# Transformer layer with layer norm, relative-position attention and an 18-expert mixture

A Trainium2 kernel in raw Bass for eight cores, and a series of changes to it. Each change is traced through the code, then its result is given.

Five engine programs run in one `nc.Block`, and counted semaphores order everything between them. The first phase walks eight slabs of 512 tokens: vector and scalar normalise a slab, tensor projects it, and sync stores K, Q and V to HBM, while squared norms and edge terms build a per-query bias row in `ebf`. The second phase walks 32 groups (a head pair and 512 queries) of 32 key chunks each: tensor writes scores into the `SP` banks, scalar takes the exponential into the four-deep `pch` ring, and tensor accumulates the values in `OA` and `OB`. Vector copies these out, divides by the sums from the ones columns and adds the result into `x_own`. The last phase applies the second norm, routing and 18 experts to two token halves, with `v_epf`, `v_var2`, `s_rs2` and `v_ac` tying scalar and vector together.

## The inputs

The reference program's inputs, by name, type and shape, before any split over the cores:

~~~text
L0_attn_x: float32 [4, 4096, 1024]
L0_attn_Wqkv: float32 [3072, 1024]
L0_attn_bqkv: float32 [3072]
L0_attn_Wr: float32 [257, 64]
L0_attn_br: float32 [257]
L0_ffn_shared_up: float32 [2, 512, 1024]
L0_ffn_shared_down: float32 [2, 1024, 512]
L0_ffn_routed_up: float32 [16, 512, 1024]
L0_ffn_routed_down: float32 [16, 1024, 512]
L0_ffn_router_w: float32 [16, 1024]
~~~

## The kernel

This version passes the check below. Parts that the changes do not touch are left out, as marked.

~~~python
import contextlib
import numpy as np
import ml_dtypes
import concourse.bass as bass
import concourse.mybir as mybir
from concourse.bass_utils import run_bass_kernel_spmd
F32 = mybir.dt.float32
BF16 = mybir.dt.bfloat16
AF = mybir.ActivationFunctionType
ALU = mybir.AluOpType
AX = mybir.AxisListType
BF = ml_dtypes.bfloat16
H, HD, D, S, NQ = 16, 64, 1024, 4096, 2048
NKC, NQT, NE, ED = 32, 16, 18, 512
NG = 32
EPS = 1e-5
MSLACK = 24.0
VR, VL, VO, VB = 0, 1, 2, 3
def band_piece(kc, qt):
    p = (kc if kc != 31 else -1) - qt + 1
    return p if 0 <= p < 3 else None
def band_steps(g):
    return (26, 27, 28, 29, 30, 31) if g == 0 else (12, 13, 14, 20, 22, 30)
def kc_at(c):
    q4, i, band = 4 * (c // NKC % 4), c % NKC, band_steps(c // NKC)
    if i in band:
        return (q4 - 1 + band.index(i)) % NKC
    return (q4 + 5 + i - sum(b < i for b in band)) % NKC
def rp_step(g, j):
    return (3 * j if g == 0 else 12 + 3 * j if g == 1 else (g - 1) * NKC + (14, 17, 21, 24)[j])
def score_banks():
    qk, rp, had, k = {}, {}, [None] * 3, 0
    for c in range(NG * NKC):
        n = 3 if c < (NG - 1) * NKC else 2
        k = k % n
        qk[c] = (k, had[k])
        had[k] = ("exp", c)
        k += 1
        for g in (0, c // NKC + 1):
            for j in range(4):
                if g < NG and rp_step(g, j) == c:
                    k = k % n
                    rp[g, j] = (k, had[k])
# ... lines 44 to 46 left out
def up_at(th, e, i):
    if e < 2:
        return th * 144 + i // 4 * 8 + e * 4 + i % 4
    return th * 144 + e * 8 + i
def down_at(th, e, i):
    if e < 2:
        return th * 288 + i // 8 * 16 + e * 8 + i % 8
    return th * 288 + e * 16 + i
def q_spans(qblk, kc):
    out = []
    for j in range(4):
        qt = qblk * 4 + j
        if band_piece(kc, qt) is not None:
            v = VB
        elif kc >= 16:
            v = VO
        else:
            v = VR if kc > qt else VL
        if out and out[-1][2] == v:
            out[-1][1] = j + 1
# ... lines 67 to 69 left out
def build_program():
    nc = bass.Bass("TRN2", target_bir_lowering=False)
    es = contextlib.ExitStack()
    din = lambda n, s, dt=F32: nc.dram_tensor(n, s, dt, kind="ExternalInput")
# ... lines 74 to 85 left out
    out_d = nc.dram_tensor("out", [D, NQ], F32, kind="ExternalOutput")
    k_hbm = nc.dram_tensor("k_hbm", [8, 128, S], BF16)
    q_hbm = nc.dram_tensor("q_hbm", [8, 128, NQ], BF16)
    v_hbm = nc.dram_tensor("v_hbm", [NKC, 128, D], BF16)
    e_hbm = nc.dram_tensor("e_hbm", [2, 64, NQ], BF16)
    gate_hbm = nc.dram_tensor("gate_hbm", [2, 16, 1024], BF16)
    rp_hbm = nc.dram_tensor("rp_hbm", [2, 8, 128, 512], BF16)
    sbt = lambda n, s, dt: es.enter_context(nc.sbuf_tensor(n, s, dt))
# ... lines 94 to 116 left out
    X_B = bass.AP(x_own, 0, [[16384, 128], [1, 16384]]).bitcast(BF16)
# ... lines 118 to 141 left out
    ROW_F = bass.AP(rowbf, 0, [[2048, 128], [1, 2048]]).bitcast(F32)
# ... lines 143 to 155 left out
    MX, SM = route[:, 512:520], route[:, 520:528]
# ... lines 157 to 161 left out
    SP = [es.enter_context(nc.psum_tensor("SP0", [128, 1024], F32)),
          es.enter_context(nc.psum_tensor("SP1", [128, 1024], F32))]
    OA = es.enter_context(nc.psum_tensor("OA", [128, 512], F32))
    OB = es.enter_context(nc.psum_tensor("OB", [128, 512], F32))
    SP.append(es.enter_context(nc.psum_tensor("SP2", [128, 1024], F32)))
    PP = [SP[2][:, 0:512], SP[2][:, 512:1024]]
    qk_bank, rp_bank, st_had = score_banks()
    OO = [OA, OB]
    VP = SP[0]
    UP = [SP[0][:, 0:512], SP[0][:, 512:1024]]
    DN = [SP[1][:, 0:512], SP[1][:, 512:1024], OA[:, :], OB[:, :]]
    NRM = SP[1][0:64, 0:512]
    EDP = SP[1][0:64, 512:1024]
    def sems(names):
        return [es.enter_context(nc.semaphore(n)) for n in names.split()]
# ... lines 177 to 188 left out
    d_v = sems("d_v0 d_v1")
    d_va = sems("d_va0 d_va1 d_va2")
    d_q = sems("d_q0 d_q1")
    d_er = sems("d_er0 d_er1")
    d_pos = sems("d_pos0 d_pos1")
    d_rpw, t_rp, v_rp, v_patch = sems("d_rpw t_rp v_rp v_patch")
    t_qk, s_exp, t_pv, t_oa, v_oa, v_ob, v_epf = sems("t_qk s_exp t_pv t_oa v_oa v_ob v_epf")
    d_wrt, d_gst, d_out = sems("d_wrt d_gst d_out")
    d_gb = sems("d_gb0 d_gb1")
# ... lines 198 to 204 left out
    def sync_x(E, s_i):
        E.dma_start(out=xslab[s_i % 2].rearrange("p (c q) -> p c q", c=8),
                    in_=bass.AP(xT, s_i * 512, [[S, 128], [128 * S, 8], [1, 512]])
                    ).then_inc(d_x[s_i % 2], 16)
    def sync_q_rows(E, g):
        b, ch, q0 = g % 2, g // 4, (g % 4) * 512
        for hh in range(2):
            E.dma_start(out=qaug[b][hh][0:64, :].rearrange("p (v q) -> p v q", v=4),
                        in_=bass.AP(q_hbm, (ch * 128 + hh * 64) * NQ + q0,
                                    [[NQ, 64], [0, 4], [1, 512]])).then_inc(d_q[b], 16)
    def sync_e_store(E, blk):
        E.wait_ge(v_e, blk + 1)
        E.dma_start(out=bass.AP(e_hbm, blk * 512, [[NQ, 64], [64 * NQ, 2], [1, 512]]),
                    in_=ebf.rearrange("p (n q) -> p n q", n=2)[:, :, blk * 512:(blk + 1) * 512]
                    ).then_inc(d_e, 16)
    def sync_e_rows(E, g):
        b, ch, q0 = g % 2, g // 4, (g % 4) * 512
        E.wait_ge(d_e, 16 * min(g + 1, 4))
        for hh in range(2):
            E.dma_start(out=qaug[b][hh][64:66, :].rearrange("p (v q) -> p v q", v=4),
                        in_=bass.AP(e_hbm, (ch * 2 + hh) * NQ + q0,
                                    [[64 * NQ, 2], [16 * NQ, 4], [1, 512]])
                        ).then_inc(d_er[b], 16)
# ... lines 228 to 238 left out
    def sync_x_own(E, c):
        if c:
            E.wait_ge(d_xo, 16 * c)
        E.dma_start(out=x_own[:, c * 2048:(c + 1) * 2048],
                    in_=xT.ap()[c * 128:(c + 1) * 128, 0:2048]).then_inc(d_xo, 16)
# ... lines 244 to 252 left out
    def sync_program(E):
# ... lines 254 to 258 left out
                       (f32c[0:1, 2048:3072], bv_row.ap()),
                       (bedge[0:64, :], bedge_i.ap()),
                       (f32c[0:1, 3072:3584], brpad_i.ap())):
            E.dma_start(out=dst, in_=s).then_inc(d_const, 16)
        sync_x(E, 1)
        E.wait_ge(v_rows0, 1)
        E.dma_start(out=wraug[66:67, :], in_=rowbf[0:1, 1024:1536]).then_inc(d_br, 16)
        E.dma_start(out=wraug[67:68, :], in_=rowbf[0:1, 1536:2048]).then_inc(d_br, 16)
        E.wait_ge(v_xln, 1)
        sync_x(E, 2)
        for s_i in range(8):
            for j in range(pr_base[s_i + 1] - pr_base[s_i]):
                g = pr_base[s_i] + j
                hbm = k_hbm if j < 8 else q_hbm
                E.wait_ge(s_pr, g + 1)
                E.dma_start(out=hbm.ap()[j % 8, :, s_i * 512:(s_i + 1) * 512],
                            in_=kst[g % 4]).then_inc(d_kst[g % 4], 16)
            if s_i == 1:
                E.wait_ge(d_kst[0], 16 * 3)
                E.wait_ge(p_ones, 1)
                sync_q_rows(E, 0)
            for tc in range(4):
                kc = s_i * 4 + tc
                if s_i == 7 and tc == 2:
                    sync_e_store(E, 0)
                    sync_e_rows(E, 0)
                E.wait_ge(v_v, 2 * kc + 2)
                E.dma_start(out=v_hbm.ap()[kc], in_=vstage[kc % 2]).then_inc(d_vst[kc % 2], 16)
                if tc == 2 and s_i + 3 < 8:
                    E.wait_ge(v_xln, s_i + 2)
                    sync_x(E, s_i + 3)
        E.wait_ge(d_kst[0], 16 * 7)
        sync_q_rows(E, 1)
        sync_e_store(E, 1)
        sync_e_rows(E, 1)
        sync_pos(E, 0)
        E.wait_ge(t_v, 64)
        sync_x_own(E, 0)
        sync_e_store(E, 2)
        sync_e_store(E, 3)
        sync_pos(E, 1)
        for i in range(4):
            E.wait_ge(d_kst[i], 16 * 24)
        for g in range(1, NG - 1):
            E.wait_ge(t_qk, NKC * g)
            sync_q_rows(E, g + 1)
            sync_e_rows(E, g + 1)
            if g % 4 == 2 and g < 28:
                sync_x_own(E, g // 4 + 1)
            sync_pos(E, g + 1)
        for th in range(2):
            if th == 0:
                sync_gates(E, 0)
            for i in range(16):
                c, jp = i // 2, i % 2
                q0 = th * 1024 + jp * 512
                E.wait_ge(v_d, down_at(th, NE - 1, i) + 1)
# ... lines 316 to 319 left out
        E.wait_ge(d_out, 16 * 32)
    def gpsimd_k_load(E, ch):
        for hh in range(2):
            E.dma_start(out=kaug[ch % 2][hh][0:64, :],
                        in_=k_hbm.ap()[ch, hh * 64:(hh + 1) * 64, :]).then_inc(d_k[ch % 2], 16)
    def gpsimd_v_load(E, ch, lo, hi, sem):
        va = vaug[ch % 2].rearrange("p (k c) -> p k c", c=192)
        for hh in range(2):
            E.dma_start(out=va[:, lo:hi, hh * 128:hh * 128 + 64],
                        in_=bass.AP(v_hbm, lo * 128 * D + ch * 128 + hh * 64,
                                    [[D, 128], [128 * D, hi - lo], [1, 64]])
                        ).then_inc(sem, 16)
    def gpsimd_program(E):
# ... lines 333 to 343 left out
        E.memset(vaug[0].rearrange("p (k c) -> p k c", c=192)[:, :, 64:128], 1.0)
        E.drain().then_inc(p_ones, 1)
        E.wait_ge(d_vst[0], 16 * 8)
        E.wait_ge(d_vst[1], 16 * 8)
        gpsimd_v_load(E, 0, 0, 16, d_va[0])
        E.wait_ge(t_v, 48)
        E.memset(big1[64:66, 0:8192], 1.0)
        E.drain().then_inc(p_ones, 1)
        E.wait_ge(v_xln, 8)
        E.memset(big1[64:66, 8192:16384], 1.0)
        E.drain().then_inc(p_ones, 1)
        E.wait_ge(d_vst[0], 16 * 14)
        E.wait_ge(d_vst[1], 16 * 14)
        gpsimd_v_load(E, 0, 16, 28, d_va[1])
        E.wait_ge(d_kst[0], 16 * 23)
        gpsimd_k_load(E, 0)
        E.wait_ge(d_vst[0], 16 * 16)
        E.wait_ge(d_vst[1], 16 * 16)
        gpsimd_v_load(E, 0, 28, 32, d_va[2])
        for i in range(4):
            E.wait_ge(d_kst[i], 16 * 24)
        E.wait_ge(d_e, 64)
        E.memset(vaug[1].rearrange("p (k c) -> p k c", c=192)[:, :, 64:128], 1.0)
        E.drain().then_inc(p_ones, 1)
        for ch in range(1, 8):
            E.wait_ge(t_pv, max(4 * (ch - 1), 1) * NKC)
            gpsimd_k_load(E, ch)
            gpsimd_v_load(E, ch, 0, 32, d_v[ch % 2])
        for th in range(2):
            for e in range(NE):
                n = th * NE + e
                if n == 0:
                    E.wait_ge(t_pv, 28 * NKC)
                elif n == 1:
                    E.wait_ge(d_rpw, 16 * NG)
                    E.wait_ge(v_patch, 16)
                else:
                    E.wait_ge(t_u, up_at((n - 2) // NE, (n - 2) % NE, 7) + 1)
                E.dma_start(out=wup[e % 2].rearrange("p (c q) -> p c q", c=8),
                            in_=bass.AP(wupT, e * D * ED, [[ED, 128], [128 * ED, 8], [1, ED]])
                            ).then_inc(d_wu[e % 2], 16)
                if n == 0:
                    E.wait_ge(t_qk, 31 * NKC)
                elif n == 1:
                    E.wait_ge(t_pv, NG * NKC)
                else:
                    E.wait_ge(t_d, down_at((n - 2) // NE, (n - 2) % NE, 15) + 1)
                E.dma_start(out=wdn[e % 2].rearrange("p (c q) -> p c q", c=4),
                            in_=bass.AP(wdnT, e * D * ED, [[D, 128], [128 * D, 4], [1, D]])
                            ).then_inc(d_wd[e % 2], 16)
    def mm(E, dst, lhsT, rhs, start, stop):
        return E.matmul(dst, lhsT, rhs, start=start, stop=stop, skip_group_check=True)
    def tensor_norms(E, s_i, j):
        g = pr_base[s_i] + j
        fc = j % 8
        E.wait_ge(v_sqp, g + 1)
        if j == 0 and s_i:
            if s_i <= 4:
                E.wait_ge(s_nq, s_i)
            else:
                E.wait_ge(v_nk, s_i)
        if j == 8:
            E.wait_ge(v_nk, s_i + 1)
            if s_i:
                E.wait_ge(v_ed, s_i)
        r = mm(E, NRM, hsel[:, fc * 64:(fc + 1) * 64], sqr[g % 4], fc == 0, fc == 7)
        if j >= 8:
            r = mm(E, EDP, wedge[:, fc * 64:(fc + 1) * 64], kst[g % 4], fc == 0, fc == 7)
        r.then_inc(t_nrm, 1)
    def tensor_stats(E, s_i, c):
        n = s_i * 8 + c
        if c == 0 and s_i:
            E.wait_ge(v_st, s_i)
        E.wait_ge(s_cast, n + 1)
        mm(E, OA[:, :], mean_bf[:, :], xlnsl[s_i % 3][:, c * 512:(c + 1) * 512], c == 0, c == 7)
        E.wait_ge(s_sq, n + 1)
        mm(E, OB[:, :], mean_bf[:, :], xsq[c % 2], c == 0, c == 7).then_inc(t_sq, 1)
    def tensor_bank(E, had):
        if had is not None and had[0] == "exp":
            E.wait_ge(s_exp, had[1] + 1)
        elif had is not None:
            E.wait_ge(v_rp, had[1] * 8 + had[2] * 2 + 2)
# ... lines 426 to 432 left out
               wraug[0:68, 128:385], True, True).then_inc(t_rp, 1)
    def tensor_qk(E, c):
        g, kc = c // NKC, kc_at(c)
        b, qblk = g % 2, g % 4
        spans = q_spans(qblk, kc)
        k, had = qk_bank[c]
        tensor_bank(E, had)
        for hh in range(2):
            k_t = kaug[(g // 4) % 2][hh][0:66, kc * 128:(kc + 1) * 128]
            bank = SP[k][:, hh * 512:(hh + 1) * 512]
            for lo, hi, v in spans:
                r = mm(E, bank[:, lo * 128:hi * 128], k_t,
                       qaug[b][hh][0:66, v * 512 + lo * 128:v * 512 + hi * 128],
                       True, v != VB)
                if v == VB:
                    for j in range(lo, hi):
                        col = (hh * 4 + j) * 384 + band_piece(kc, qblk * 4 + j) * 128
                        r = mm(E, bank[:, j * 128:(j + 1) * 128], pos[b][:, col:col + 128],
                               iden_bf[:, :], False, j == hi - 1)
        r.then_inc(t_qk, 1)
    def tensor_pv(E, c):
        g, i, kc = c // NKC, c % NKC, kc_at(c)
        E.wait_ge(s_exp, c + 1)
        ch = g // 4
        va = vaug[ch % 2]
        if c < NKC and kc in (5, 16, 28):
            E.wait_ge(d_va[(5, 16, 28).index(kc)], 32)
        if c % (4 * NKC) == 0 and ch:
            E.wait_ge(d_v[ch % 2], 32 * ((ch + 1) // 2))
        for hh in range(2):
            if i == 0 and g:
                E.wait_ge(v_oa if hh == 0 else v_ob, g)
            r = mm(E, OO[hh][:, :], va[:, kc * 192 + hh * 64:kc * 192 + hh * 64 + 128],
                   pch[c % 4][:, hh * 512:(hh + 1) * 512], i == 0, i == NKC - 1)
            if hh == 0 and i == NKC - 1:
                r.then_inc(t_oa, 1)
        r.then_inc(t_pv, 1)
    def tensor_stats2(E, blk, c):
        n = blk * 8 + c
        E.wait_ge(v_c2 if blk < 2 else s_c2, n % 16 + 1)
        mm(E, PP[0], mean_bf[:, :],
           xln2[blk // 2][:, c * 1024 + blk % 2 * 512:c * 1024 + blk % 2 * 512 + 512],
           c == 0, c == 7)
        E.wait_ge(v_q2 if blk < 2 else s_q2, n % 16 + 1)
        mm(E, PP[1], mean_bf[:, :], xsqe[c % 4], c == 0, c == 7).then_inc(t_s2, 1)
    def tensor_logits(E, th):
        for tc in range(8):
            for dc in range(8):
                r = mm(E, PP[0][:, tc * 16:(tc + 1) * 16],
                       xln2[th][:, dc * 1024 + tc * 128:dc * 1024 + (tc + 1) * 128],
                       wrt_sb[:, dc * 16:(dc + 1) * 16], dc == 0, dc == 7)
        r.then_inc(t_lg, 1)
# ... lines 485 to 502 left out
    def tensor_down(E, th, e, i):
# ... lines 504 to 511 left out
        if d == 2:
            E.wait_ge(v_oa, NG)
            E.wait_ge(v_ob, NG)
        if d >= 4:
            E.wait_ge(v_d, d - 3)
# ... lines 517 to 521 left out
    def tensor_program(E):
# ... lines 523 to 533 left out
        for s_i in range(8):
            x_s = xlnsl[s_i % 3]
            E.wait_ge(v_xln, s_i + 1)
            if s_i == 0:
                E.wait_ge(d_wk, 128)
            n_g = pr_base[s_i + 1] - pr_base[s_i]
            for u in range(n_g + 8):
                if u < n_g:
                    g = pr_base[s_i] + u
                    fc = u % 8
                    w_t = wk if u < 8 else wq
                    if s_i == 0 and u == 8:
                        E.wait_ge(d_wq, 128)
                    if g >= 2:
                        E.wait_ge(s_pr, g - 1)
                    for dc in range(8):
                        r = mm(E, PP[g % 2][:, :],
                               w_t[:, dc * 1024 + fc * 128:dc * 1024 + (fc + 1) * 128],
                               x_s[:, dc * 512:(dc + 1) * 512], dc == 0, dc == 7)
                    r.then_inc(t_pr, 1)
                else:
                    h = u - n_g
                    tc, jp = h // 2, h % 2
                    n = s_i * 8 + h
                    if s_i == 0 and h == 0:
                        E.wait_ge(d_wv, 128)
                    if n >= 2:
                        E.wait_ge(v_v, n - 1)
                    for dc in range(8):
                        r = mm(E, VP[:, jp * 512:(jp + 1) * 512],
                               x_s[:, dc * 512 + tc * 128:dc * 512 + (tc + 1) * 128],
                               wv[:, dc * 1024 + jp * 512:dc * 1024 + (jp + 1) * 512],
                               dc == 0, dc == 7)
                    r.then_inc(t_v, 1)
                    if h and s_i + 2 < 8:
                        tensor_stats(E, s_i + 2, h - 1)
                for j in ((u - 3,) if s_i < 7 or u < 8 else (5, 6) if u == 8 else (u - 2,)):
                    if 0 <= j < n_g:
                        tensor_norms(E, s_i, j)
                if s_i == 0 and 1 <= u < 9:
                    tensor_stats(E, 1, u - 1)
            if s_i + 2 < 8:
                tensor_stats(E, s_i + 2, 7)
        E.wait_ge(v_v, 64)
        E.wait_ge(s_pr, 96)
        E.wait_ge(v_nk, 8)
        E.wait_ge(d_br, 32)
        for c in range(NG * NKC):
            g, i, kc = c // NKC, c % NKC, kc_at(c)
            qblk, ch = g % 4, g // 4
            if i == 0:
                E.wait_ge(d_q[g % 2], 32 * (g // 2 + 1))
                E.wait_ge(d_er[g % 2], 32 * (g // 2 + 1))
                if qblk == 0:
                    E.wait_ge(p_ones, 2 if ch == 0 else 4)
                    E.wait_ge(d_k[ch % 2], 32 * (ch // 2 + 1))
            if i == band_steps(g)[0]:
                E.wait_ge(d_pos[g % 2], 16 * (g // 2 + 1))
            if qblk == 0 and kc == 31:
                E.wait_ge(v_patch, 2 * ch + 1)
            if qblk == 3 and kc == 16:
                E.wait_ge(v_patch, 2 * ch + 2)
            tensor_qk(E, c)
            for gr in (0, g + 1):
                for jr in range(4):
                    if gr < NG and c == rp_step(gr, jr):
                        if jr == 0:
                            E.wait_ge(d_q[gr % 2], 32 * (gr // 2 + 1))
                            E.wait_ge(d_er[gr % 2], 32 * (gr // 2 + 1))
                        tensor_rp(E, gr, jr)
            if g == NG - 1 and 2 <= i < 10:
                if i == 2:
                    tensor_bank(E, st_had)
                tensor_stats2(E, 0, i - 2)
            if g == NG - 1 and 17 <= i < 25:
                if i == 17:
                    E.wait_ge(v_st2, 1)
                tensor_stats2(E, 1, i - 17)
            if c >= 3 and not (g and i == 3):
                if g and i == 4:
                    tensor_pv(E, c - 4)
                tensor_pv(E, c - 3)
        for c in range(NG * NKC - 3, NG * NKC):
            tensor_pv(E, c)
        for th in range(2):
# ... lines 619 to 662 left out
        for i in range(16):
            tensor_down(E, 1, NE - 1, i)
    def vector_rp(E, g):
        for r in range(8):
            n = g * 8 + r
            E.wait_ge(t_rp, n + 1)
            if r == 0 and g:
                E.wait_ge(d_rpw, 16 * g)
            lg = SP[rp_bank[g, r // 2][0]][:, r % 2 * 512:r % 2 * 512 + 257]
            E.tensor_copy(rpsb[:, r * 512 + 128:r * 512 + 385], lg)
            E.tensor_copy(rpsb[:, r * 512:r * 512 + 128], lg[:, 0:1].to_broadcast([128, 128]))
            E.tensor_copy(rpsb[:, r * 512 + 385:(r + 1) * 512],
                          lg[:, 256:257].to_broadcast([128, 127]))
            E.drain().then_inc(v_rp, 1)
    def vector_edges(E, g):
        if g % 4 in (0, 3):
            j, ecol = (0, 384) if g % 4 == 0 else (3, 128)
            E.drain()
            for hh in range(2):
                E.tensor_copy(scal[:, 24 + hh:25 + hh],
                              rpsb[:, (hh * 4 + j) * 512 + ecol:(hh * 4 + j) * 512 + ecol + 1])
            E.drain()
    def vector_patch(E, g):
        if g % 4 in (0, 3):
            j, p, col = (0, 0, 0) if g % 4 == 0 else (3, 2, 1)
            E.wait_ge(d_pos[g % 2], 16 * (g // 2 + 1))
            for hh in range(2):
                at = (hh * 4 + j) * 384 + p * 128
                E.tensor_scalar(ptmp, pos[g % 2][:, at:at + 128], scal[:, 24 + hh:25 + hh],
                                nbr[:, col:col + 1], ALU.subtract, ALU.mult)
                E.drain()
                E.tensor_scalar(pos[g % 2][:, at:at + 128], ptmp, scal[:, 24 + hh:25 + hh],
                                None, ALU.add)
                E.drain()
            E.drain().then_inc(v_patch, 1)
    def vector_ln(E, s_i, k):
        b = s_i % 2
        if k == 0:
            E.wait_ge(t_sq, (s_i + 1) * 8)
            E.tensor_copy(BC1, OA[:, :])
            E.drain()
            E.tensor_mul(BC2, BC1, BC1)
            E.drain()
        elif k == 1:
            E.tensor_sub(BC2, OB[:, :], BC2)
            E.drain().then_inc(v_st, 1)
            E.tensor_scalar(BC2, BC2, 1.0, EPS, ALU.mult, ALU.add)
            E.drain()
        elif k == 2:
            E.reciprocal(BC2[:, 0:256], BC2[:, 0:256])
        elif k == 3:
            E.reciprocal(BC2[:, 256:512], BC2[:, 256:512])
            E.drain().then_inc(v_var, 1)
        else:
            c = (k - 4) // 2 * 2
            t3 = T1.rearrange("p (c q) -> p c q", c=2)
            if k % 2 == 0:
                E.tensor_sub(t3, xslab[b][:, c * 512:(c + 2) * 512].rearrange(
                    "p (c q) -> p c q", c=2), BC1.unsqueeze(1).to_broadcast([128, 2, 512]))
                E.drain()
            else:
                if k == 5:
                    E.wait_ge(s_rs, s_i + 1)
                E.tensor_mul(xlnsl[s_i % 3][:, c * 512:(c + 2) * 512].rearrange(
                    "p (c q) -> p c q", c=2), t3, BC2.unsqueeze(1).to_broadcast([128, 2, 512]))
                E.drain()
                if k == 11:
                    E.drain().then_inc(v_xln, 1)
    def vector_bias_rows(E, blk, steps=range(4)):
        lo, hi = blk * 512, (blk + 1) * 512
        ET = f32c[0:64, lo:hi]
        for k in steps:
            if k == 0:
                E.tensor_scalar(ET, sqn[:, lo:hi], scal[0:64, 18:19], scal[0:64, 5:6],
                                ALU.mult, ALU.add)
                E.drain()
            elif k == 1:
                E.tensor_sub(ET, edg[:, lo:hi], ET)
                E.drain()
            elif k == 2:
                E.tensor_copy(ebf[:, lo:hi], ET)
                E.drain()
            else:
                E.tensor_sub(ebf[:, 2048 + lo:2048 + hi], ET, ebf[:, lo:hi])
                E.drain().then_inc(v_e, 1)
    def vector_finish(E, g, steps=range(4)):
        o = osb if g < NG - 1 else osb_last
        for k in steps:
            if k == 0:
                E.reciprocal(rec[0:64, :], o[0][64:128, :])
            elif k == 1:
                E.reciprocal(rec[64:128, :], o[1][0:64, :])
                E.drain()
            elif k == 2:
                E.tensor_mul(onm[0:64, :], o[0][0:64, :], rec[0:64, :])
                E.tensor_mul(onm[64:128, :], o[1][64:128, :], rec[64:128, :])
                E.drain()
            else:
                if g % 4 == 0:
                    E.wait_ge(d_xo, 16 * (g // 4 + 1))
                at = (g // 4) * 2048 + (g % 4) * 512
                E.tensor_add(x_own[:, at:at + 512], x_own[:, at:at + 512], onm)
                E.drain().then_inc(v_epf, 1)
    def vector_out(E, g):
        o = osb if g < NG - 1 else osb_last
        E.wait_ge(t_oa, g + 1)
        if g == NG - 1:
            E.wait_ge(t_s2, 16)
        E.tensor_copy(o[0], OA[:, :]).then_inc(v_oa, 1)
        E.wait_ge(t_pv, NKC * (g + 1))
        E.tensor_copy(o[1], OB[:, :]).then_inc(v_ob, 1)
        E.drain()
    def vector_cast2(E, blk, lo, hi):
        for c in range(lo, hi):
            n = blk * 8 + c
            x_c = x_own[:, c * 2048 + blk * 512:c * 2048 + (blk + 1) * 512]
            E.tensor_copy(xln2[0][:, c * 1024 + blk * 512:c * 1024 + (blk + 1) * 512],
                          x_c).then_inc(v_c2, 1)
            if n >= 4:
                E.wait_ge(t_s2, n - 3)
            E.tensor_mul(xsqe[c % 4], x_c, x_c).then_inc(v_q2, 1)
    def vector_ln2(E, blk, k):
        if k == 0:
            E.wait_ge(t_s2, (blk + 1) * 8)
            E.tensor_copy(BC1e[blk], PP[0])
            E.drain()
            E.tensor_mul(BC2e[blk], BC1e[blk], BC1e[blk])
            E.drain()
        elif k == 1:
            E.tensor_sub(BC2e[blk], PP[1], BC2e[blk])
            E.drain().then_inc(v_st2, 1)
            E.tensor_scalar(BC2e[blk], BC2e[blk], 1.0, EPS, ALU.mult, ALU.add)
            E.drain()
        elif k == 2:
            E.reciprocal(BC2e[blk][:, 0:256], BC2e[blk][:, 0:256])
        elif k == 3:
            E.reciprocal(BC2e[blk][:, 256:512], BC2e[blk][:, 256:512])
            E.drain().then_inc(v_var2, 1)
        else:
            c = (k - 4) // 2 * 2
            t3 = T1e.rearrange("p (c q) -> p c q", c=2)
            x3 = x_own[:, :].rearrange("p (c q) -> p c q", c=8)
            o3 = xln2[blk // 2].rearrange("p (c q) -> p c q", c=8)
            if k % 2 == 0:
                E.tensor_sub(t3, x3[:, c:c + 2, blk * 512:(blk + 1) * 512],
                             BC1e[blk].unsqueeze(1).to_broadcast([128, 2, 512]))
                E.drain()
            else:
                if k == 5:
                    E.wait_ge(s_rs2, blk + 1)
                E.tensor_mul(o3[:, c:c + 2, blk % 2 * 512:blk % 2 * 512 + 512], t3,
                             BC2e[blk].unsqueeze(1).to_broadcast([128, 2, 512]))
                E.drain()
                if k == 11:
                    E.drain().then_inc(v_x2, 1)
# ... lines 818 to 858 left out
    def vector_gateT(E, th):
        E.wait_ge(t_gt, th + 1)
        for jp in range(2):
            E.tensor_copy(gateT[th][:, jp * 512:(jp + 1) * 512],
                          PP[jp][0:16, :]).then_inc(v_gt, 1)
    def vector_act(E, th, e, i):
        ec, jp = i // 2, i % 2
        n, r_i = th * NE + e, th * 16 + e - 2
        if i == 0:
            E.wait_ge(d_gb[r_i % 2], 16 * (r_i // 2 + 1))
            if n >= 2:
                E.wait_ge(t_d, down_at((n - 2) // NE, (n - 2) % NE, 15) + 1)
        E.wait_ge(s_u, up_at(th, e, i) + 1)
        E.tensor_mul(act[e % 2][:, ec * 1024 + jp * 512:ec * 1024 + (jp + 1) * 512],
                     gel[(r_i * 8 + i) % 4], gbc[r_i % 2][:, jp * 512:(jp + 1) * 512]
                     ).then_inc(v_ac, 1)
# ... lines 875 to 880 left out
    def vector_program(E):
# ... lines 882 to 887 left out
        E.tensor_copy(rowbf[0:1, 1024:1536], f32c[0:1, 3072:3584])
        E.drain()
        E.tensor_sub(rowbf[0:1, 1536:2048], f32c[0:1, 3072:3584], rowbf[0:1, 1024:1536])
        E.drain().then_inc(v_rows0, 1)
        E.wait_ge(d_w, 32)
        E.tensor_mul(sqr[0][0:64, :], wraug[0:64, :], wraug[0:64, :])
        E.drain().then_inc(v_wr2, 1)
        E.wait_ge(t_bc0, 1)
        E.tensor_copy(bVbc[:, :], VP[:, 0:1024])
        E.tensor_copy(f32c[0:64, 0:512], PP[0][0:64, :])
        E.reduce_max(scal[0:64, 0:1], PP[1][0:64, 128:385], axis=AX.X)
        E.drain().then_inc(v_mx, 1)
        E.tensor_scalar(f32c[0:64, 512:1024], f32c[0:64, 0:512], -1.0, None, ALU.mult)
        E.drain()
        E.tensor_max(f32c[0:64, 512:1024], f32c[0:64, 512:1024], f32c[0:64, 0:512])
        E.drain()
        E.reduce_max(scal[0:64, 3:4], f32c[0:64, 640:897], axis=AX.X)
        E.drain()
        E.tensor_scalar(scal[0:64, 5:6], scal[0:64, 3:4], -MSLACK, None, ALU.add)
        E.drain().then_inc(v_bc0, 1)
        for k in range(12):
            vector_ln(E, 0, k)
        for s_i in range(8):
            n_g = pr_base[s_i + 1] - pr_base[s_i]
            for u in range(n_g + 8):
                if u == (11 if s_i < 7 else 10):
                    E.wait_ge(t_nrm, pr_base[s_i] + 8)
                    E.reduce_max(scal[0:64, 8 + s_i:9 + s_i], NRM, axis=AX.X
                                 ).then_inc(v_nk, 1)
                    if s_i == 7:
                        E.drain()
                        E.reduce_max(scal[0:64, 16:17], scal[0:64, 8:16], axis=AX.X)
                        E.drain().then_inc(v_km, 1)
                        E.wait_ge(s_km, 1)
                        E.tensor_add(scal[0:64, 18:19], scal[0:64, 17:18], scal[0:64, 2:3])
                        E.drain()
                        E.wait_ge(s_nq, 4)
                if u == 19 and n_g == 16:
                    E.wait_ge(t_nrm, pr_base[s_i] + 16)
                    E.tensor_scalar(edg[:, s_i * 512:(s_i + 1) * 512], EDP, bedge[0:64, 0:1],
                                    None, ALU.add).then_inc(v_ed, 1)
                if u < n_g:
                    g = pr_base[s_i] + u
                    E.wait_ge(s_pr, g + 1)
                    if g >= 4:
                        E.wait_ge(t_nrm, g - 3)
                    E.tensor_mul(sqr[g % 4], kst[g % 4], kst[g % 4]).then_inc(v_sqp, 1)
                else:
                    h = u - n_g
                    kc, jp = s_i * 4 + h // 2, h % 2
                    E.wait_ge(t_v, s_i * 8 + h + 1)
                    if kc >= 2:
                        E.wait_ge(d_vst[kc % 2], 16 * (kc // 2))
                    E.tensor_add(vstage[kc % 2][:, jp * 512:(jp + 1) * 512],
                                 VP[:, jp * 512:(jp + 1) * 512],
                                 bVbc[:, jp * 512:(jp + 1) * 512]).then_inc(v_v, 1)
                if s_i == 7 and 10 <= u < 13:
                    vector_bias_rows(E, 0, ([0], [1, 2], [3])[u - 10])
                k = u - 9 if s_i == 0 else u
                if s_i + 1 < 8 and 0 <= k < 12:
                    vector_ln(E, s_i + 1, k)
        vector_bias_rows(E, 1)
        vector_rp(E, 0)
        vector_edges(E, 0)
        vector_bias_rows(E, 2)
        vector_bias_rows(E, 3)
        for g in range(NG - 2):
            vector_rp(E, g + 1)
            if g == 0:
                vector_patch(E, 0)
            vector_edges(E, g + 1)
            vector_out(E, g)
            vector_finish(E, g, [0, 1])
            vector_patch(E, g + 1)
            vector_finish(E, g, [2, 3])
        vector_rp(E, NG - 1)
        vector_edges(E, NG - 1)
        E.wait_ge(t_qk, 28 * NKC)
        vector_cast2(E, 0, 0, 4)
        vector_out(E, NG - 2)
        vector_cast2(E, 0, 4, 8)
        for k in range(4):
            vector_ln2(E, 0, k)
        vector_patch(E, NG - 1)
        vector_cast2(E, 1, 0, 8)
        for k in range(4, 12):
            vector_ln2(E, 0, k)
        vector_out(E, NG - 1)
        for k in range(12):
            vector_ln2(E, 1, k)
        for th in range(2):
            if th:
                for i in range(16):
                    vector_down(E, 0, NE - 1, i)
            for e in range(2):
                for i in range(8):
                    vector_down(E, th, e, i)
            if th == 0:
                for k in range(7):
                    vector_route(E, 0, k)
            for i in range(8, 16):
                vector_down(E, th, 0, i)
            if th == 0:
                vector_gateT(E, 0)
            for i in range(8, 16):
                vector_down(E, th, 1, i)
            for e in range(2, NE):
                for i in range(8):
                    vector_act(E, th, e, i)
                    if th == 0 and e == 3 and i % 2:
                        vector_finish(E, NG - 2, [i // 2])
                    if th == 0 and i % 2:
                        if e in (6, 7, 8):
                            vector_ln2(E, 2, (e - 6) * 4 + i // 2)
                        if e in (10, 11, 12):
                            vector_ln2(E, 3, (e - 10) * 4 + i // 2)
                        if e in (14, 15) and (e - 14) * 4 + i // 2 < 7:
                            vector_route(E, 1, (e - 14) * 4 + i // 2)
                if th == 0 and e == NE - 1:
                    vector_gateT(E, 1)
                if th == 0 and e == 2:
                    vector_finish(E, NG - 1)
                if e > 2:
                    for i in range(16):
                        vector_down(E, th, e - 1, i)
        for i in range(16):
            vector_down(E, 1, NE - 1, i)
    def scalar_stats(E, s_i, c):
        n = s_i * 8 + c
        if c == 0:
            E.wait_ge(d_x[s_i % 2], 16 * (s_i // 2 + 1))
            if s_i >= 3:
                E.wait_ge(t_v, 8 * (s_i - 2))
        x_c = xslab[s_i % 2][:, c * 512:(c + 1) * 512]
        E.copy(xlnsl[s_i % 3][:, c * 512:(c + 1) * 512], x_c).then_inc(s_cast, 1)
        if n >= 2:
            E.wait_ge(t_sq, n - 1)
        E.square(xsq[c % 2], x_c).then_inc(s_sq, 1)
    def scalar_rstd(E, s_i):
        E.wait_ge(v_var, s_i + 1)
        E.sqrt(BC2, BC2).then_inc(s_rs, 1)
    def scalar_cast2(E, blk):
        E.wait_ge(v_epf, NG)
        for c in range(8):
            n = blk * 8 + c
            x_c = x_own[:, c * 2048 + blk * 512:c * 2048 + (blk + 1) * 512]
            E.copy(xln2[1][:, c * 1024 + blk % 2 * 512:c * 1024 + blk % 2 * 512 + 512],
                   x_c).then_inc(s_c2, 1)
            E.wait_ge(t_s2, n - 3)
            E.square(xsqe[c % 4], x_c).then_inc(s_q2, 1)
    def scalar_rstd2(E, blk):
        E.wait_ge(v_var2, blk + 1)
        E.sqrt(BC2e[blk], BC2e[blk]).then_inc(s_rs2, 1)
    def scalar_route(E, th):
        E.wait_ge(v_lg, th + 1)
        E.activation(W1, W0, AF.Exp).then_inc(s_ex, 1)
    def scalar_gelu(E, th, e, i):
        ec, jp = (i % 4, i // 4) if e < 2 else (i // 2, i % 2)
        n, u = th * NE + e, up_at(th, e, i)
        E.wait_ge(t_u, u + 1)
        if e < 2:
            if n >= 2 and i == 0:
                E.wait_ge(t_d, down_at((n - 2) // NE, (n - 2) % NE, 15) + 1)
            dst = act[e % 2][:, ec * 1024 + jp * 512:ec * 1024 + (jp + 1) * 512]
        else:
            at = (th * 16 + e - 2) * 8 + i
            if at >= 4:
                E.wait_ge(v_ac, at - 3)
            dst = gel[at % 4]
        E.activation(dst, UP[u % 2], AF.Gelu).then_inc(s_u, 1)
    def scalar_program(E):
# ... lines 1059 to 1064 left out
        for s_i in range(8):
            n_g = pr_base[s_i + 1] - pr_base[s_i]
            for j in range(n_g):
                g = pr_base[s_i] + j
                fc = j % 8
# ... lines 1070 to 1075 left out
                    scalar_rstd(E, s_i + 1)
                E.wait_ge(t_pr, g + 1)
                if g >= 4:
                    E.wait_ge(d_kst[g % 4], 16 * (g // 4))
                    E.wait_ge(t_nrm, g - 3)
                if g == 0:
                    E.wait_ge(v_rows0, 1)
                E.activation(kst[g % 4], PP[g % 2][:, :], AF.Identity, bias=bias[:, fc:fc + 1],
                             scale=0.125 if j < 8 else 1.0).then_inc(s_pr, 1)
            for c in range(8):
                if s_i + 2 < 8:
                    scalar_stats(E, s_i + 2, c)
                if n_g == 16 and c == 4:
                    E.wait_ge(t_nrm, pr_base[s_i] + 16)
                    E.sqrt(sqn[:, s_i * 512:(s_i + 1) * 512], NRM).then_inc(s_nq, 1)
        E.wait_ge(v_km, 1)
        E.sqrt(scal[0:64, 17:18], scal[0:64, 16:17]).then_inc(s_km, 1)
        E.activation(scal[0:1, 20:21], ones_bf[0:1, 0:1], AF.Exp)
        for c in range(NG * NKC):
            E.wait_ge(t_qk, c + 1)
            if c >= 4:
                E.wait_ge(t_pv, c - 3)
            E.activation(pch[c % 4], SP[qk_bank[c][0]][:, :], AF.Exp).then_inc(s_exp, 1)
            if c == (NG - 1) * NKC + 17:
                scalar_rstd2(E, 0)
        for th in range(2):
            for i in range(4):
                scalar_gelu(E, th, 0, i)
            if th == 0:
                scalar_rstd2(E, 1)
            for i in range(4):
                scalar_gelu(E, th, 1, i)
            if th == 0:
                scalar_route(E, 0)
            for e in range(2):
                for i in range(4, 8):
                    scalar_gelu(E, th, e, i)
            for e in range(2, NE):
                if th == 0 and e in (7, 11):
                    scalar_rstd2(E, 2 if e == 7 else 3)
                for i in range(8):
                    scalar_gelu(E, th, e, i)
                    if th == 0 and e == 14 and i == 4:
                        scalar_route(E, 1)
                if th == 0 and e in (5, 9):
                    scalar_cast2(E, 2 if e == 5 else 3)
    with nc.Block() as block:
        block.sync(sync_program)
        block.gpsimd(gpsimd_program)
        block.tensor(tensor_program)
        block.vector(vector_program)
        block.scalar(scalar_program)
    es.close()
    return nc
_CACHE = {}
def _prep_core_inputs(inputs, c):
# ... lines 1132 to 1134 left out
    if key not in _CACHE:
        Wqkv = np.asarray(inputs["L0_attn_Wqkv"]).reshape(16, 3, 64, 1024)
        WQ = Wqkv[:, 0].reshape(1024, 1024)
        WK = Wqkv[:, 1].reshape(1024, 1024)
        WV = Wqkv[:, 2].reshape(1024, 1024)
# ... lines 1140 to 1189 left out
_NC = None
def kernel(**inputs):
    global _NC
    in_maps = [_prep_core_inputs(inputs, c) for c in range(8)]
    if _NC is None:
        _NC = build_program()
# ... lines 1196 to 1204 left out
~~~

## The check

Each version is built for the chip and then run in the instruction-level simulator with its race detector on. The run must end, and the outputs must be finite and agree with the reference within bounds. A version can fail by a data race (a PSUM bank conflict among them), a semaphore race, a deadlock, NaN or inf, wrong values, a read of memory that it has not written, or a refusal by the build. The simulator fills memory that was never written with NaN and refuses most reads of bytes that still belong to an earlier tile.

## Change 1, to the kernel above

~~~diff
--- before.py
+++ after.py
@@ -281,12 +281,13 @@
                 kc = s_i * 4 + tc
                 if s_i == 7 and tc == 2:
                     sync_e_store(E, 0)
-                    sync_e_rows(E, 0)
                 E.wait_ge(v_v, 2 * kc + 2)
                 E.dma_start(out=v_hbm.ap()[kc], in_=vstage[kc % 2]).then_inc(d_vst[kc % 2], 16)
                 if tc == 2 and s_i + 3 < 8:
                     E.wait_ge(v_xln, s_i + 2)
                     sync_x(E, s_i + 3)
+                if s_i == 7 and tc == 2:
+                    sync_e_rows(E, 0)
         E.wait_ge(d_kst[0], 16 * 7)
         sync_q_rows(E, 1)
         sync_e_store(E, 1)
@@ -567,9 +568,8 @@
                     r.then_inc(t_v, 1)
                     if h and s_i + 2 < 8:
                         tensor_stats(E, s_i + 2, h - 1)
-                for j in ((u - 3,) if s_i < 7 or u < 8 else (5, 6) if u == 8 else (u - 2,)):
-                    if 0 <= j < n_g:
-                        tensor_norms(E, s_i, j)
+                if 3 <= u < n_g + 3:
+                    tensor_norms(E, s_i, u - 3)
                 if s_i == 0 and 1 <= u < 9:
                     tensor_stats(E, 1, u - 1)
             if s_i + 2 < 8:
@@ -910,7 +910,7 @@
         for s_i in range(8):
             n_g = pr_base[s_i + 1] - pr_base[s_i]
             for u in range(n_g + 8):
-                if u == (11 if s_i < 7 else 10):
+                if u == 11:
                     E.wait_ge(t_nrm, pr_base[s_i] + 8)
                     E.reduce_max(scal[0:64, 8 + s_i:9 + s_i], NRM, axis=AX.X
                                  ).then_inc(v_nk, 1)
@@ -941,8 +941,8 @@
                     E.tensor_add(vstage[kc % 2][:, jp * 512:(jp + 1) * 512],
                                  VP[:, jp * 512:(jp + 1) * 512],
                                  bVbc[:, jp * 512:(jp + 1) * 512]).then_inc(v_v, 1)
-                if s_i == 7 and 10 <= u < 13:
-                    vector_bias_rows(E, 0, ([0], [1, 2], [3])[u - 10])
+                if s_i == 7 and 11 <= u < 14:
+                    vector_bias_rows(E, 0, ([0], [1, 2], [3])[u - 11])
                 k = u - 9 if s_i == 0 else u
                 if s_i + 1 < 8 and 0 <= k < 12:
                     vector_ln(E, s_i + 1, k)
~~~

The change moves `sync_e_rows(E, 0)` after the `v_hbm` store in the last slab, gives that slab the common `tensor_norms` schedule, and shifts its `NRM` reduction and `vector_bias_rows` steps one unit later. Two things are to be checked: whether `v_e` can reach 1 without any store that sync issues after `sync_e_store`, and whether the last slab's `tensor_norms` can all finish before vector's `t_nrm` wait blocks what they need.

With eight K projections in slab 7, units 8 to 15 are V units `h` 0 to 7. Step 3 of `vector_bias_rows(E, 0)` now runs at unit 13, after the `vstage` add for `kc` 30. That add waits `d_vst[0]` at `16 * (kc // 2)` = 240, the fifteen stores of even chunks 0 to 28. Sync issues chunk 28 at `tc` 0, behind `v_v` 58 from vector unit 9, so it stands ahead of `sync_e_store(E, 0)` at `tc` 2. `v_e` reaches 1 with no later store. The moved rows wait behind `v_v` 62, which unit 13 supplies, and `d_e` 16.

Tensor runs norm j at unit j + 3, so the eighth comes at unit 10. It needs `v_sqp` 96 from vector unit 7, and the V matmul ahead of it needs `v_v` 57 from vector unit 8. Vector waits `t_nrm` 96 only at unit 11. Its `sqr` wait at unit u asks for norm u - 4, which tensor issues at unit u - 1. Scalar supplies `s_km` after its eighth activation, once `v_km` is raised. No wait closes a circle.

Verdict: it passes the check.

Result: the version passed the check.

## Change 2, on top of change 1

~~~diff
--- before.py
+++ after.py
@@ -952,16 +952,13 @@
         vector_bias_rows(E, 2)
         vector_bias_rows(E, 3)
         for g in range(NG - 2):
-            vector_rp(E, g + 1)
             if g == 0:
                 vector_patch(E, 0)
-            vector_edges(E, g + 1)
+            vector_rp(E, g + 1)
+            vector_patch(E, g + 1)
             vector_out(E, g)
-            vector_finish(E, g, [0, 1])
-            vector_patch(E, g + 1)
-            vector_finish(E, g, [2, 3])
+            vector_finish(E, g)
         vector_rp(E, NG - 1)
-        vector_edges(E, NG - 1)
         E.wait_ge(t_qk, 28 * NKC)
         vector_cast2(E, 0, 0, 4)
         vector_out(E, NG - 2)
@@ -972,8 +969,11 @@
         vector_cast2(E, 1, 0, 8)
         for k in range(4, 12):
             vector_ln2(E, 0, k)
+        for k in range(4):
+            vector_ln2(E, 1, k)
+        vector_finish(E, NG - 2)
         vector_out(E, NG - 1)
-        for k in range(12):
+        for k in range(4, 12):
             vector_ln2(E, 1, k)
         for th in range(2):
             if th:
~~~

The change drops the `vector_edges` calls after group 0, reorders `vector_patch`, `vector_out` and `vector_finish` in the group loop, and runs `vector_finish(E, NG - 2)` and part of `vector_ln2` before the last `vector_out`. Two things are to be checked: whether `scal[:, 24:26]` holds the current group's edge values at each `vector_patch`, and whether group `NG - 2` is added into `x_own` exactly once.

`vector_edges(E, 0)` is the only edge call left, and it fills `scal[:, 24:26]` from group 0's `rpsb`. `vector_patch` acts on every group with `g % 4 in (0, 3)`, sixteen in all. The fifteen after group 0 compute `(pos - scal) * nbr + scal` with group 0's scalars, which is one fault.

`vector_finish(E, NG - 2)` now runs ahead of the last `vector_out`, while the expert loop still holds `if th == 0 and e == 3 and i % 2:` with `vector_finish(E, NG - 2, [i // 2])`. The last `vector_out` fills `osb_last`, so `osb` still holds group 30. Steps 0 to 2 rebuild the same `rec` and `onm`, and step 3 at `i` 7 adds `onm` a second time.

The columns start at 7 * 2048 + 2 * 512: features 896 to 1023 of queries 1024 to 1535. `vector_ln2(E, 2, k)` reads that doubled sum. No wait hangs, since `v_epf` merely reaches 33, and `v_ac` 28 still puts `scalar_cast2` behind the second addition, so both faults surface only in the output. Stale scalars reweight softmax terms, while the doubled term enters the residual sum unscaled, and the values come out wrong there.

Verdict: it gives wrong values.

Result: the version gave wrong values.

~~~text
output 0 (4, 4096, 1024): relative error 4.783e-02 (under 2e-2 is asked for); farthest at (0, 1172, 980): 7.488002300262451 for 3.8817179203033447
~~~

## Change 3, to the kernel above

~~~diff
--- before.py
+++ after.py
@@ -1027,7 +1027,6 @@
         E.wait_ge(v_var, s_i + 1)
         E.sqrt(BC2, BC2).then_inc(s_rs, 1)
     def scalar_cast2(E, blk):
-        E.wait_ge(v_epf, NG)
         for c in range(8):
             n = blk * 8 + c
             x_c = x_own[:, c * 2048 + blk * 512:c * 2048 + (blk + 1) * 512]
@@ -1098,11 +1097,10 @@
             E.activation(pch[c % 4], SP[qk_bank[c][0]][:, :], AF.Exp).then_inc(s_exp, 1)
             if c == (NG - 1) * NKC + 17:
                 scalar_rstd2(E, 0)
+        scalar_rstd2(E, 1)
         for th in range(2):
             for i in range(4):
                 scalar_gelu(E, th, 0, i)
-            if th == 0:
-                scalar_rstd2(E, 1)
             for i in range(4):
                 scalar_gelu(E, th, 1, i)
             if th == 0:
~~~

The change removes the `v_epf` wait from `scalar_cast2` and moves `scalar_rstd2(E, 1)` ahead of the first `scalar_gelu` calls. Two things are to be checked: whether the remaining waits order every `x_own` read in `scalar_cast2` after the `vector_finish` writes to those columns, and whether `v_var2` can reach 2 without any work that depends on a `scalar_gelu` result.

`scalar_cast2(E, 2)` follows the gelus of `e` 5, whose last, `at` = 31, waits `v_ac` 28. Vector raises `v_ac` once per `vector_act`, eight per expert from `e` 2 on, so 28 means `e` 5, `i` 3. In vector's program `vector_finish(E, NG - 1)` follows the eight acts of `e` 2, and the add for group 30 follows the sixteenth act; both end in `E.drain()`. Groups 0 to 29 finish in the group loop. The Trainium skill's page "PSUM — Partial Sum Buffer" says VectorE's queue is strict FIFO and a drain waits for an idle engine. Hence 28 covers all 32 additions, and `scalar_cast2(E, 3)` comes later still.

The second `v_var2` increment is in `vector_ln2(E, 1, 3)`, behind `vector_out(E, NG - 1)` with its waits on `t_oa` 32, `t_s2` 16 and `t_pv` 1024. Tensor reaches those from 1,024 exponentials and earlier vector work, and scalar issues all the exponentials and `scalar_rstd2(E, 0)` before the moved call. None of these waits names `s_u`. Vector reads the root in `BC2e[1]` only past `s_rs2` 2.

Verdict: it passes the check.

Result: the version passed the check.

## Change 4, to the kernel above

~~~diff
--- before.py
+++ after.py
@@ -910,7 +910,7 @@
         for s_i in range(8):
             n_g = pr_base[s_i + 1] - pr_base[s_i]
             for u in range(n_g + 8):
-                if u == (11 if s_i < 7 else 10):
+                if u == 11:
                     E.wait_ge(t_nrm, pr_base[s_i] + 8)
                     E.reduce_max(scal[0:64, 8 + s_i:9 + s_i], NRM, axis=AX.X
                                  ).then_inc(v_nk, 1)
@@ -941,8 +941,8 @@
                     E.tensor_add(vstage[kc % 2][:, jp * 512:(jp + 1) * 512],
                                  VP[:, jp * 512:(jp + 1) * 512],
                                  bVbc[:, jp * 512:(jp + 1) * 512]).then_inc(v_v, 1)
-                if s_i == 7 and 10 <= u < 13:
-                    vector_bias_rows(E, 0, ([0], [1, 2], [3])[u - 10])
+                if s_i == 7 and 11 <= u < 15:
+                    vector_bias_rows(E, 0, [u - 11])
                 k = u - 9 if s_i == 0 else u
                 if s_i + 1 < 8 and 0 <= k < 12:
                     vector_ln(E, s_i + 1, k)
~~~

The change moves the last slab's `NRM` reduction from unit 10 to unit 11 and spreads `vector_bias_rows(E, 0)` over units 11 to 14, one step each. Two things are to be checked: whether vector can reach the `v_e` increment at unit 14 without a `vstage` store that sync issues only after `sync_e_store`, and whether `scal[0:64, 18:19]`, `sqn` and `edg` are final before the steps that read them.

Step 3 at unit 14 follows that unit's add, `h` 6 and `kc` 31, which waits `d_vst[1]` 240: the fifteen stores of odd chunks 1 to 29. Sync issues chunk 29 at `tc` 1, behind `v_v` 60 from vector unit 11, and only then reaches `sync_e_store(E, 0)` at `tc` 2. The add also waits `t_v` 63, and tensor's unit 14 asks `v_v` 61, which vector unit 12 gives. `v_e` therefore reaches 1 without the stores of chunks 30 and 31.

The unit 11 block waits `t_nrm` 96. Tensor issues the eighth norm at its unit 9, from `u - 2`, on `v_sqp` 96 of vector unit 7. The block raises `v_km`, waits `s_km` 1, writes `scal[0:64, 18:19]`, drains and waits `s_nq` 4, all ahead of step 0 in the same unit. Scalar gives `s_km` once its slab 7 activations are done. `s_nq` 4 covers the four roots into `sqn`. Vector itself wrote `edg` at unit 19 of the four 16-projection slabs, and step 0's drain separates it from step 1. Every operand is final when read.

Verdict: it passes the check.

Result: the version passed the check.

## Change 5, to the kernel above

~~~diff
--- before.py
+++ after.py
@@ -281,12 +281,13 @@
                 kc = s_i * 4 + tc
                 if s_i == 7 and tc == 2:
                     sync_e_store(E, 0)
-                    sync_e_rows(E, 0)
                 E.wait_ge(v_v, 2 * kc + 2)
                 E.dma_start(out=v_hbm.ap()[kc], in_=vstage[kc % 2]).then_inc(d_vst[kc % 2], 16)
                 if tc == 2 and s_i + 3 < 8:
                     E.wait_ge(v_xln, s_i + 2)
                     sync_x(E, s_i + 3)
+                if s_i == 7 and tc == 2:
+                    sync_e_rows(E, 0)
         E.wait_ge(d_kst[0], 16 * 7)
         sync_q_rows(E, 1)
         sync_e_store(E, 1)
~~~

The change moves `sync_e_rows(E, 0)` in the last slab from directly after `sync_e_store(E, 0)` to after the `v_hbm` store of the same chunk. Two things are to be checked: whether the `v_v` wait now ahead of `sync_e_rows` can be met without the rows it loads, and whether the `d_e` and `d_er` waits still order the `e_hbm` store, the `qaug` load and its tensor reads.

The wait at chunk 30 is `v_v` 62: 56 increments from seven slabs and six more by vector unit 13. Vector's adds up to there wait `t_v` 62 and, for chunk 30, `d_vst[0]` 240, met by the stores of even chunks up to 28. Chunk 28 goes out at `tc` 0. Tensor looks at `d_er` only in the group loop, at `i == 0` and ahead of `tensor_rp`, after all V units. `v_v` 62 thus comes without the rows. `sync_x` between them is not issued, as `s_i + 3` is 10.

`sync_e_store(E, 0)` adds 16 to `d_e`, and `sync_e_store(E, 1)` stands after the slab loop, so `d_e` 16 is the full count of that single store. The Trainium skill's page "DMA: Bandwidth & Descriptors" says the full 16 means all data landed. The two row loads then bring `d_er[0]` to 32, and tensor waits exactly 32 before `tensor_qk(E, 0)`. The next load into those rows of `qaug[0]` is `sync_e_rows(E, 2)`, behind `t_qk` 32. Store, load and reads keep their order.

Verdict: it passes the check.

Result: the version passed the check.
